# A change to a kernel

A Trainium2 kernel in raw Bass. Each change is traced through the code before it is run; then its result is given, and at the end why.

## The inputs

From the reference program:

~~~python
kernel_name = 'mk_early_fusion_d2_tok_img256_r4_4693ea'
~~~

The reference program's inputs, by name, type and shape:

~~~text
x: float32 [32, 64, 64, 3]
txt: float32 [32, 32, 64]
L0_tok_fc0_w: float32 [3, 32]
L0_tok_fc0_b: float32 [32]
L0_tok_sw0: float32 [32, 32, 20, 20]
L0_tok_cw0: float32 [32, 32]
L0_tok_cb0: float32 [32]
L0_tok_sw1: float32 [32, 32, 20, 20]
L0_tok_cw1: float32 [32, 32]
L0_tok_cb1: float32 [32]
L0_tok_sw2: float32 [32, 32, 20, 20]
L0_tok_cw2: float32 [32, 32]
L0_tok_cb2: float32 [32]
L0_tok_sw3: float32 [32, 32, 20, 20]
L0_tok_cw3: float32 [32, 32]
L0_tok_cb3: float32 [32]
L0_tok_fc1_w: float32 [32, 64]
L0_tok_fc1_b: float32 [64]
L0_tok_fc2_w: float32 [64, 1]
L0_tok_fc2_b: float32 [1]
L0_attn_Q: float32 [8, 64, 64]
L0_attn_E: float32 [8, 64, 64]
L0_ffn_router_w1: float32 [64, 32]
L0_ffn_router_b1: float32 [32]
L0_ffn_router_w2: float32 [32, 6]
L0_ffn_router_b2: float32 [6]
L0_ffn_expert_w1: float32 [6, 64, 64]
L0_ffn_expert_b1: float32 [6, 64]
L0_ffn_expert_w2: float32 [6, 64, 64]
L0_ffn_expert_b2: float32 [6, 64]
L0_ffn_expert_w3: float32 [6, 64, 64]
L0_ffn_expert_b3: float32 [6, 64]
L1_attn_W_fused: float32 [195, 64]
L1_attn_W0: float32 [64, 256]
L1_attn_W1: float32 [256, 64]
L1_attn_P0: float32 [64, 256]
L1_attn_P1: float32 [256, 64]
L1_ffn_gate_w: float32 [64, 8]
L1_ffn_gate_b: float32 [8]
L1_ffn_w1: float32 [8, 64, 256]
L1_ffn_b1: float32 [8, 256]
L1_ffn_w2: float32 [8, 256, 64]
L1_ffn_b2: float32 [8, 64]
~~~

## The kernel

This version passes the check below. Parts that the changes do not touch are left out, as marked.

~~~python
from contextlib import ExitStack
import numpy as np
import concourse.bass as bass
from concourse import mybir
F32 = mybir.dt.float32
ALU = mybir.AluOpType
ACT = mybir.ActivationFunctionType
AX = mybir.AxisListType
NB = 32
NT = 96
DM = 64
TOK = NB * NT
EPS = 1e-5
MAX_LR = 0.1
def bc(ap, *shape):
    return ap.broadcast_to(list(shape))
class Steps:
    def __init__(self, eng, sem, base=0):
        self.eng, self.sem, self.base, self.n = eng, sem, base, 0
    def mark(self, ins):
        ins.then_inc(self.sem, 1)
        self.n += 1
        return self.n
    def link(self, ins):
        self.mark(ins)
        self.eng.wait_ge(self.sem, self.base + self.n)
C = 32
S = 64
# ... lines 29 to 51 left out
        rows = np.array([k * 16 + b * 8 + j for j in range(KJ) for k in range(KG)])
# ... lines 53 to 78 left out
        sb = lambda n, sh: ctx.enter_context(nc.sbuf_tensor("im_" + n, sh, F32))
        sem = lambda n: ctx.enter_context(nc.semaphore("im_" + n))
# ... lines 81 to 99 left out
        zeroed, loaded = sem("zeroed"), sem("loaded")
# ... lines 101 to 125 left out
        w_in, bias_in, xi_in = sem("w_in"), sem("bias_in"), [sem("xi_in0"), sem("xi_in1")]
# ... lines 127 to 397 left out
        ps = ctx.enter_context(nc.psum_tensor(f"ln_ps{turn}", [DM, 4, 512], F32))
        step, var_ready, root_ready, normed = sems["step"], sems["var_ready"], sems["root_ready"], sems["normed"]
        turned, copied_a, copied_v = sems["turned"], sems["copied_a"], sems["copied_v"]
# ... lines 401 to 446 left out
        sb = lambda n, sh: ctx.enter_context(nc.sbuf_tensor(n, sh, F32))
        pb = lambda n, sh: ctx.enter_context(nc.psum_tensor(n, sh, F32))
        sem = lambda n: ctx.enter_context(nc.semaphore(n))
# ... lines 450 to 587 left out
        sb = lambda n, sh: ctx.enter_context(nc.sbuf_tensor("ff_" + n, sh, F32))
        pb = lambda n, sh: ctx.enter_context(nc.psum_tensor("ff_" + n, sh, F32))
        sem = lambda n: ctx.enter_context(nc.semaphore("ff_" + n))
# ... lines 591 to 601 left out
        score = sb("score", [NT, NB, NE])
# ... lines 603 to 616 left out
        step = sem("step")
# ... lines 618 to 748 left out
def best_expert(nc, H, XT, ident, gate_w, gate_b, w1, b1, w2, b2):
# ... lines 750 to 755 left out
    with ExitStack() as ctx:
        sb = lambda n, sh: ctx.enter_context(nc.sbuf_tensor("sw_" + n, sh, F32))
        pb = lambda n, sh: ctx.enter_context(nc.psum_tensor("sw_" + n, sh, F32))
        sem = lambda n: ctx.enter_context(nc.semaphore("sw_" + n))
# ... lines 760 to 764 left out
        pr, score, chosen = sb("pr", [NT, NB, NE]), sb("score", [NT, NB, NE]), sb("chosen", [NT, NB, NE])
# ... lines 766 to 777 left out
        g_rows = sb("g_rows", [NE, 2, N])
# ... lines 779 to 783 left out
        centred, exp_ready, step = sem("centred"), sem("exp_ready"), sem("step")
        ch_ready, turned, taken, counted, g_stored = sem("ch_ready"), sem("turned"), sem("taken"), sem("counted"), sem("g_stored")
# ... lines 786 to 940 left out
FH = 256
NC = 16
NCH = NT // NC
QB = 8
HB = NB // 2
def memory_tensors(nc, ctx):
    sb = lambda n, sh: ctx.enter_context(nc.sbuf_tensor("mem_" + n, sh, F32))
    dr = lambda n, sh: nc.dram_tensor("mem_" + n + "_dram", sh, F32).ap()
    return dict(
        a0=sb("a0", [DM, FH]),
        b0=sb("b0", [128, 2, 2, 128]),
        b0t=sb("b0t", [128, FH]),
        z_base=sb("z_base", [128, 2, NB, NT]),
        w_bs=sb("w_bs", [128, NCH - 1, 4, NT]), g_bs=sb("g_bs", [128, NCH - 1, 4, NT]),
        c_f=sb("c_f", [128, NB, NT]),
        v_y=sb("v_y", [128, HB, NT]),
        w_rows=dr("w_rows", [NT, NCH, NB, NC]),
        g_rows=dr("g_rows", [NT, NCH, NB, NC]),
        w_t=dr("w_t", [NT, TOK]),
        k_t=dr("k_t", [DM, TOK]), q_t=dr("q_t", [DM, TOK]), qc_t=dr("qc_t", [DM, TOK]),
        hist_h=dr("hist_h", [128, 2, NCH, NB, NC]), hist_dz=dr("hist_dz", [128, 2, NCH, NB, NC]),
# ... lines 962 to 964 left out
def memory_setup(nc, M, H, XT, ident, inject, W_fused, W0, W1, P0, P1):
    NQ = 3 * DM
    G = 4
    N = G * NT
    NG = NB // G
    with ExitStack() as ctx:
        sb = lambda n, sh: ctx.enter_context(nc.sbuf_tensor("ms_" + n, sh, F32))
        pb = lambda n, sh: ctx.enter_context(nc.psum_tensor("ms_" + n, sh, F32))
        sem = lambda n: ctx.enter_context(nc.semaphore("ms_" + n))
# ... lines 974 to 978 left out
        sg = sb("sg", [NT, 2, 2, NQ])
        nrm = sb("nrm", [NT, 4, 2 * NB])
        keep, eta, theta, work = sb("keep", [128, NB, NT]), sb("eta", [128, NB, NT]), sb("theta", [128, NB, NT]), sb("work", [128, NB, NT])
# ... lines 982 to 985 left out
        flat = lambda t: t[:, :, :].rearrange("p b t -> p (b t)")
        loaded, turned, taken = sem("loaded"), sem("turned"), sem("taken")
        k_stored = sem("k_stored")
        step, zeroed = sem("step"), sem("zeroed")
        fp_ready = sem("fp_ready")
        gram_read, stored = sem("gram_read"), sem("stored")
# ... lines 992 to 998 left out
        with nc.Block() as block:
            @block.sync
            def _(sp):
# ... lines 1002 to 1014 left out
                sp.wait_ge(made, MADE["rows"])
                sp.dma_start(M["w_rows"].rearrange("t c b s -> t (c b s)"), flat(eta)[0:NT]).then_inc(stored, 16)
                sp.wait_ge(made, MADE["c"])
                sp.dma_start(M["c_now"], flat(keep)).then_inc(stored, 16)
# ... lines 1019 to 1026 stand in the diff
                nc.gpsimd.memset(M["b0"][:, :, :, :], 0.0).then_inc(zeroed, 1)
            @block.tensor
# ... lines 1029 to 1107 left out
            def _(dve):
# ... lines 1109 to 1114 left out
                    ins = V.tensor_tensor(M["b0"][:, :, b2, b2 * DM:(b2 + 1) * DM], w1[:, :, :], p1[:, :, :], ALU.add)
# ... lines 1116 to 1155 left out
                s.link(V.tensor_copy(M["c_f"][:, :, 1:NT], work[:, :, 0:NT - 1]))
# ... lines 1157 to 1166 left out
                for what in range(4):
                    for g in range(NG if what != 2 else NG // 2):
                        dve.wait_ge(turned, n + 1)
                        src = psT[:, n % 4, 0:N]
                        if what < 2:
                            ins = V.tensor_copy((kT, qT)[what][:, g * N:(g + 1) * N], src[0:DM])
                        elif what == 2:
                            ins = V.tensor_copy(M["v_y"][:, g * G:(g + 1) * G, :].rearrange("p b t -> p (b t)"), src)
                        else:
                            ins = V.tensor_copy(by_chunk(eta)[:, g * G:(g + 1) * G], src[0:NT].rearrange("t (b c s) -> t b c s", b=G, s=NC))
# ... lines 1177 to 1192 left out
                V.tensor_tensor(kT[:, :], kT[:, :], flat(M["c_f"])[0:DM], ALU.mult).then_inc(made, 1)
                for m in range(2 * (NCH - 1)):
                    dve.wait_ge(bs_turned, m + 1)
                    V.tensor_copy((M["w_bs"], M["g_bs"])[m % 2][:, m // 2, :, :].rearrange("p q t -> p (q t)"), psT[:, m % 4, 0:4 * NT]).then_inc(bs_ready, 1)
# ... lines 1197 to 1202 stand in the diff
    with ExitStack() as ctx:
        sb = lambda n, sh: ctx.enter_context(nc.sbuf_tensor("sc_" + n, sh, F32))
        sem = lambda n: ctx.enter_context(nc.semaphore("sc_" + n))
# ... lines 1206 to 1236 stand in the diff
        past_y = lambda g: ps[:, 4 + g, 0:2 * QB]
        past_h = lambda g: ps[:, 4 + g, 64:64 + 4 * QB]
# ... lines 1239 to 1249 stand in the diff
        z_ready, sg_ready, h_ready, slope_ready = sem("z_ready"), sem("sg_ready"), sem("h_ready"), sem("slope_ready")
# ... lines 1251 to 1260 stand in the diff
            yield ps[:, 4, 0:2 * GW], lambda w: dy_t[:, c - 1, w, :, :].rearrange(flat), dy_rest[:, :]
        with nc.Block() as block:
            @block.sync
            def _(sp):
# ... lines 1265 to 1267 left out
                for c in range(NCH):
                    def rows(k, t, turn):
# ... lines 1270 to 1286 left out
                for n in range(2):
                    sp.wait_ge(dumped[n], 16 * NCH)
            @block.gpsimd
            def _(pool):
                P = nc.gpsimd
# ... lines 1292 to 1355 stand in the diff
                                dump(c - 1)
                            elif j >= 2:
                                act.wait_ge(turned, 5 * (c - 1) + j + 2)
                            A(parts(0), src, ACT.Copy).then_inc(hi_ready, 1)
                        for j, (src, parts, rest) in enumerate(split_work(c)):
# ... lines 1361 to 1376 stand in the diff
                MM, T = nc.tensor.matmul, nc.tensor.transpose
                pe.wait_ge(ones_in, 48)
                pe.wait_ge(split_ready, 1)
# ... lines 1380 to 1390 stand in the diff
                            mm = T(ps[:, 4, g * 128:(g + 1) * 128], hist_y[:, c - 1, g * QB:(g + 1) * QB, :].rearrange("p b s -> p (b s)"), ident[:, :])
                        mm.then_inc(turned, 1)
                        pe.wait_ge(dz_kept, 2 * c)
                        pe.wait_ge(g_masked, c * NC // 2)
                        for cc in range(c, NCH):
# ... lines 1396 to 1398 left out
                            for a in range(2):
                                for q in range(4):
                                    mm = MM(ps[:, base_bank(cc - c) + a, q * GW:(q + 1) * GW], dz_t[:, q, a * 128:(a + 1) * 128],
                                            g_mask[:, cc - 1, q, :, :].rearrange("p b t -> p (b t)"), start=True, stop=True)
                            mm.then_inc(base_done, 1)
                        pe.wait_ge(split_ready, c + 1)
# ... lines 1405 to 1419 stand in the diff
                                for b2 in range(2):
                                    mm = MM(hh(g), cols[:, b2, :], prod[:, g, a, b2 * GW:(b2 + 1) * GW], start=a + b2 == 0, stop=a + b2 == 2)
                            mm.then_inc(hh_done, 1)
                        def forward_past(g):
# ... lines 1424 to 1439 stand in the diff
                                mm = MM(yy(g)[:, b2 * GW:(b2 + 1) * GW], rows_[:, b2, :], y_prod[:, g, :], start=True, stop=True)
                            mm.then_inc(yy_done, 1)
                        def backward_past(g):
                            if c >= 1:
                                pe.wait_ge(coef_ready, 4 * (t - NC) + 2 + g + 1)
                            if c >= APART:
                                for a in range(2):
                                    for b2 in range(2):
# ... lines 1448 to 1461 stand in the diff
                        forward_past(0)
                        forward_scores(1)
# ... lines 1464 to 1468 left out
            @block.vector
            def _(dve):
# ... lines 1471 to 1477 stand in the diff
                    s.link(V.tensor_tensor(left, x, parts(0), ALU.subtract))
# ... lines 1479 to 1535 stand in the diff
                        else:
                            scaled()
                            dve.wait_ge(step, s.base + s.n)
# ... lines 1539 to 1545 stand in the diff
                            for b2 in range(2):
                                h = slice(b2 * DM, (b2 + 1) * DM)
                                ins = V.scalar_tensor_tensor(rest[h, g, :], past_y(g)[h, b2 * QB:(b2 + 1) * QB], 2.0 / DM, off[h, g, :], ALU.mult, ALU.add)
                        else:
                            ins = V.tensor_copy(rest[:, g, :], off[:, g, :])
# ... lines 1551 to 1567 stand in the diff
                        def first():
                            cf = M["c_f"][:, :, bass.ds(t, 1)].rearrange("p (c b) s -> p c (b s)", c=2)[:, :, QB * g:QB * (g + 1)]
                            V.tensor_tensor(quads(first_part[:, g, :]), quads(first_h(g)), bc(cf.unsqueeze(1), 128, 2, 2, QB), ALU.mult)
# ... lines 1571 to 1573 left out
                        else:
                            first()
# ... lines 1576 to 1584 stand in the diff
                        if c >= 1:
                            dve.wait_ge(past_h_done, 2 * (t - NC) + g + 1)
                            if c >= APART:
                                V.reduce_sum(past_sum[:, g, :].rearrange("p (x b) -> p x b", x=4), past_h3(g).rearrange("p x m b -> p x b m"), AX.X).then_inc(summed, 1)
# ... lines 1589 to 1596 left out
                    if c >= 1:
# ... lines 1598 to 1607 left out
                        def add_base(cc):
                            m = (c - 1) * (2 * NCH - c) // 2 + cc - c
                            dve.wait_ge(base_done, m + 1)
                            for a in range(2):
                                part = M["z_base"][:, a, :, cc * NC:(cc + 1) * NC]
# ... lines 1613 to 1615 left out
                        for j, (src, parts, left) in work:
                            dve.wait_ge(mid_ready, 4 * (c - 1) + j + 1)
                            dve.wait_ge(rest_ready, 4 * (c - 1) + j + 1)
                            ins = V.tensor_tensor(parts(2), left, parts(1), ALU.subtract)
                        ins.then_inc(split_ready, 1)
                        dve.wait_ge(split_ready, c + 1)
                        for cc in range(c + 1, NCH):
                            added = add_base(cc)
# ... lines 1624 to 1630 stand in the diff
                    for g in range(2):
                        V.tensor_copy(quads(z[:, g, :]), base_at(g, c * NC)).then_inc(z_ready, 1)
                    silu(s, 0, c * NC, 0)
                    assert s.n == KP, s.n
                    def one_step(turn, k, i, last):
                        t = c * NC + i
                        s = Steps(dve, step, start + KP + i * ks)
                        silu(s, 1, t, i)
                        output(s, 0, t, k)
                        output_end(s, 0, t, i)
                        if not last:
                            hidden_before(s, 0, t + 1)
                        output(s, 1, t, k)
                        gradient_scores(s, 0, t, k)
                        if not last:
                            hidden_before(s, 1, t + 1)
                        output_end(s, 1, t, i)
                        gradient_chunk(s, 0, t)
                        gradient_scores(s, 1, t, k, (lambda: add_first(s, 0, t), lambda: add_past(s, 0, t)))
                        gradient_end(s, 0, t, i)
                        if not last:
                            dve.wait_ge(dz_ready, 2 * t + 1)
                            hidden(s, 0, t + 1, i, 1 - k, turn + k)
                            silu(s, 0, t + 1, i + 1)
                        gradient_chunk(s, 1, t)
                        add_first(s, 1, t)
                        dve.wait_ge(step, s.base + s.n)
                        add_past(s, 1, t)
                        gradient_end(s, 1, t, i)
                        if not last:
# ... lines 1661 to 1671 stand in the diff
    NR = HB // 2
    with ExitStack() as ctx:
        sb = lambda n, sh: ctx.enter_context(nc.sbuf_tensor("mo_" + n, sh, F32))
        sem = lambda n: ctx.enter_context(nc.semaphore("mo_" + n))
        hist_h, hist_dz = sb("hist_h", [128, 2, NCH, NB, NC]), sb("hist_dz", [128, 2, NCH, NB, NC])
# ... lines 1677 to 1680 left out
        dz, hs = sb("dz", [128, 2, NS, 2, NT]), sb("hs", [128, 2, NS, 2, NT])
# ... lines 1682 to 1685 left out
        sg, hq, hqc = (sb(n, [128, NS, 2, NT]) for n in ("sg", "hq", "hqc"))
        psA = ctx.enter_context(nc.psum_tensor("mo_psA", [128, NS, 512], F32))
        psB = ctx.enter_context(nc.psum_tensor("mo_psB", [128, NS, 512], F32))
# ... lines 1689 to 1826 left out
def early_fusion(nc, out, A):
    with ExitStack() as ctx:
        sb = lambda n, sh: ctx.enter_context(nc.sbuf_tensor(n, sh, F32))
        ident = sb("ident", [128, 128])
# ... lines 1831 to 1862 left out
        with ExitStack() as mem:
            M = memory_tensors(nc, mem)
# ... lines 1865 to 1868 left out
            msb = lambda n, sh: mem.enter_context(nc.sbuf_tensor(n, sh, F32))
            hist_y = msb("hist_y", [128, NCH, HB, NC])
# ... lines 1871 to 1885 left out
    return dict(spectral_constants(), ident=np.eye(128, dtype=np.float32), inject=(-2 * MAX_LR * np.eye(NT)).astype(np.float32),
                cols=half, rows=np.ascontiguousarray(half.transpose(2, 1, 0)), own=np.repeat(np.eye(QB, dtype=np.float32), NC, axis=0))
# ... lines 1888 to 1898 left out
    arrays, A = {}, {}
    tok = lambda n: np.asarray(inputs["L0_tok_" + n])
    four = lambda n: [tok(f"{n}{i}") for i in range(NL)]
# ... lines 1902 to 1905 left out
        A[name] = nc.dram_tensor(f"in_{name}_dram", a.shape, mybir.dt.from_np(a.dtype), kind="ExternalInput").ap()
# ... lines 1907 to 1910 left out
~~~

## The check

Each version is built for the chip and then run in the instruction-level simulator with its race detector on. The run must end, and the outputs must be finite and agree with the reference within bounds. A version can fail by a data race, a semaphore race, a deadlock, NaN or inf, wrong values, a read of memory that it has not written, or a refusal by the build. The simulator fills memory that was never written with NaN and refuses most reads of bytes that still belong to an earlier tile.

## Change 1, to the kernel above

~~~diff
--- before.py
+++ after.py
@@ -1019,8 +1019,11 @@
                 sp.wait_ge(made, MADE["qc"])
                 sp.dma_start(M["qc_t"], fp[0:DM, 0:16, :].rearrange("p a c -> p (a c)")).then_inc(stored, 16)
                 sp.wait_ge(made, MADE["g"])
-                sp.dma_start(M["g_rows"].rearrange("t c b s -> t (c b s)"), flat(theta)[0:NT]).then_inc(stored, 16)
-                sp.wait_ge(stored, 16 * 7)
+                for h in range(2):
+                    for g in range(2):
+                        rows = flat(theta)[0:NT].rearrange("t (c b x) -> t c b x", c=NCH, b=4)[:, :, 2 * h + g, :]
+                        sp.dma_start(M["g_rows"].rearrange("t c (b q) s -> t c b (q s)", b=4)[:, :, 2 * g + h, :], rows).then_inc(stored, 16)
+                sp.wait_ge(stored, 16 * 10)
                 sp.wait_ge(k_stored, 16)
             @block.gpsimd
             def _(pool):
@@ -1197,6 +1200,9 @@
                 dve.wait_ge(bs_ready, 2 * (NCH - 1))
 BF16 = mybir.dt.bfloat16
 PAIRS = ((0, 0), (0, 1), (1, 0), (1, 1), (0, 2), (2, 0))
+def top(x):
+    x = x.bitcast(BF16)
+    return x[(*(slice(None) for _ in x.shape[:-1]), slice(1, None, 2))]
 def memory_scan(nc, M, H_room, hist_y, ident, cols_in, rows_in, own_in):
     GW = QB * NC
     APART = 4
@@ -1206,31 +1212,28 @@
         bf = lambda n, sh: ctx.enter_context(nc.sbuf_tensor("sc_" + n, sh, BF16))
         h_t, dy_t = bf("h_t", [128, NCH - 1, 3, 4, FH]), bf("dy_t", [128, NCH - 1, 3, 2, 128])
         h_f, dy_f = bf("h_f", [128, NCH - 1, 3, 2, NB * NC]), bf("dy_f", [128, NCH - 1, 3, HB * NC])
-        b0_f, b0_t = bf("b0_f", [128, 3, 2, 2, 128]), bf("b0_t", [128, 3, FH])
-        h_now, dy_now = bf("h_now", [128, 2, 3, 4 * QB]), bf("dy_now", [128, 2, 3, 2 * QB])
+        b0_f, b0_t = bf("b0_f", [128, 3, 2, 2, DM]), bf("b0_t", [128, 3, FH])
+        h_now, dy_now = sb("h_now", [128, 2, 3, 4 * QB]), sb("dy_now", [128, 2, 3, 2 * QB])
         dz_t = sb("dz_t", [128, 4, FH])
         hist_h, hist_dz = sb("hist_h", [128, 2, 2, NB, NC]), sb("hist_dz", [128, 2, 2, NB, NC])
         g_mask = sb("g_mask", [128, NCH - 1, 4, QB, NC])
         wm = sb("wm", [128, 2, 2, NCH - 1, 2 * QB])
         own = sb("own", [128, QB])
-        coef, coef_rest = sb("coef", [128, 2, NCH - 1, 2 * QB]), sb("coef_rest", [128, 2, NCH - 1, 2 * QB])
-        coef_y, coef_h = bf("coef_y", [128, 2, 3, NCH - 1, 2 * QB]), bf("coef_h", [128, 2, 3, NCH - 1, 2 * QB])
+        coef_y, coef_h = sb("coef_y", [128, 2, 3, NCH - 1, 2 * QB]), sb("coef_h", [128, 2, 3, NCH - 1, 2 * QB])
         room = H_room[:, :, :].rearrange("p b d -> p (b d)")
         prod, z_prod = (room[:, n * 1024:(n + 1) * 1024].rearrange("p (g a x) -> p g a x", g=2, a=2) for n in range(2))
         dy_rest = sb("dy_rest", [128, 2 * GW])
-        now_rest = sb("now_rest", [128, 2, 4 * QB])
         y_prod = sb("y_prod", [128, 2, GW])
         y_w = sb("y_w", [128, 2, GW])
         w_row = sb("w_row", [128, 2, HB * NC])
         g_row = sb("g_row", [128, 2, NB * NC])
         past_sum, zsum, z_before, z, sg, slope, hs, hg, first_part, dh, dh2 = (sb(n, [128, 2, 4 * QB]) for n in ("past_sum", "zsum", "z_before", "z", "sg", "slope", "hs", "hg", "first_part", "dh", "dh2"))
         pred, off, ysum, rest = (sb(n, [128, 2, QB]) for n in ("pred", "off", "ysum", "rest"))
-        dy_pad = sb("dy_pad", [128, 2, 2, QB])
         cols, rows_ = sb("cols", [128, 2, 128]), sb("rows", [128, 2, 128])
         ps = ctx.enter_context(nc.psum_tensor("sc_ps", [128, 8, 512], F32))
         score_h = lambda g: ps[:, g, 0:(NCH - 1) * 2 * QB].rearrange("p (c j) -> p c j", c=NCH - 1)
         score_y = lambda g: ps[:, g, 128:128 + (NCH - 1) * 2 * QB].rearrange("p (c j) -> p c j", c=NCH - 1)
-        first_y = lambda g: ps[:, g, 256:256 + QB]
+        first_y = lambda g: ps[:, g, 256:256 + 2 * QB]
         first_h = lambda g: ps[:, g, 320:320 + 4 * QB]
         hh = lambda g: ps[:, 2 + g, 0:GW]
         yy = lambda g: ps[:, 2 + g, GW:3 * GW]
@@ -1239,11 +1242,13 @@
         past_h3 = lambda g: ps[:, 4 + g, 64:64 + 12 * QB].rearrange("p (x m b) -> p x m b", x=4, m=3)
         base_bank = lambda n: 6 if n % 2 == 0 else 2
         quads = lambda x: x.rearrange("p (a c b) -> p a c b", a=2, c=2)
-        h_at = lambda x, g, c, i: x[:, :, c % 2, :, bass.ds(i, 1)].rearrange("p a (c b) s -> p a c (b s)", c=2)[:, :, :, QB * g:QB * (g + 1)]
+        h_at = lambda x, g, c, i: x[:, c % 2, :, :, bass.ds(i, 1)].rearrange("p a (c b) s -> p a c (b s)", c=2)[:, :, :, QB * g:QB * (g + 1)]
         y_at = lambda g, c, i: hist_y[:, c, QB * g:QB * (g + 1), bass.ds(i, 1)].rearrange("p b s -> p (b s)")
         cols_at = lambda x, g, t: x[:, QB * g:QB * (g + 1), bass.ds(t, 1)].rearrange("p b s -> p (b s)")
-        chunk = lambda x, a, g, c: x[:, a, c % 2, :, :].rearrange("p (c b) s -> p c b s", c=2)[:, :, QB * g:QB * (g + 1), :]
-        both = lambda x, g, c: x[:, :, c % 2, :, :].rearrange("p a (c b) s -> p a c (b s)", c=2)[:, :, :, GW * g:GW * (g + 1)]
+        upto = lambda x, g, c, n: x[:, c % 2, :, :, 0:n].rearrange("p a (c b) s -> p a c b s", c=2)[:, :, :, QB * g:QB * (g + 1), :]
+        part = lambda x, n: x.rearrange("p (b s) -> p b s", s=NC)[:, :, 0:n]
+        four = lambda x, n: x.rearrange("p a (c b s) -> p a c b s", c=2, s=NC)[:, :, :, :, 0:n]
+        over = lambda x, n: bc(x.rearrange("p (c b s) -> p c b s", c=2, s=NC)[:, :, :, 0:n].unsqueeze(1), 128, 2, 2, QB, n)
         w_in, g_rows_in = [sem("w_in0"), sem("w_in1")], [sem("g_in0"), sem("g_in1")]
         parts_ready, split_ready, hi_ready, rest_ready, mid_ready, dumped = sem("parts_ready"), sem("split_ready"), sem("hi_ready"), sem("rest_ready"), sem("mid_ready"), [sem("dumped0"), sem("dumped1")]
         ones_in, zeroed, step = sem("ones_in"), sem("zeroed"), sem("step")
@@ -1251,10 +1256,10 @@
         scores_done, coef_ready, prod_ready, hh_done, past_y_done = (sem(n) for n in ("scores_done", "coef_ready", "prod_ready", "hh_done", "past_y_done"))
         yw_ready, dy_ready, yprod_ready, yy_done, past_h_done = (sem(n) for n in ("yw_ready", "dy_ready", "yprod_ready", "yy_done", "past_h_done"))
         summed, zprod_ready, dz_ready, pool_step, wm_ready = sem("summed"), sem("zprod_ready"), sem("dz_ready"), sem("pool_step"), sem("wm_ready")
-        turned, h_kept, dz_kept, base_done, base_added, g_masked = (sem(n) for n in ("turned", "h_kept", "dz_kept", "base_done", "base_added", "g_masked"))
+        turned, h_stored, dz_kept, base_done, base_added, g_masked = (sem(n) for n in ("turned", "h_stored", "dz_kept", "base_done", "base_added", "g_masked"))
         def split_work(c):
             s, flat = (c - 1) % 2, "p a x -> p (a x)"
-            slot = hist_h[:, :, s, :, :].rearrange("p a b s -> p a (b s)")
+            slot = hist_h[:, s, :, :, :].rearrange("p a b s -> p a (b s)")
             yield slot, lambda w: h_f[:, c - 1, w, :, :], room[:, 0:1024].rearrange("p (a x) -> p a x", a=2)
             yield (hist_y[:, c - 1, :, :].rearrange(flat), lambda w: dy_f[:, c - 1, w, :], y_prod[:, :, :].rearrange(flat))
             yield (ps[:, 0:2, :].rearrange(flat), lambda w: h_t[:, c - 1, w, :, :].rearrange(flat), room[:, 1024:2048])
@@ -1292,64 +1297,60 @@
                 for t in (hist_h, hist_dz):
                     P.memset(t[:, :, :, :, :], 0.0).then_inc(zeroed, 1)
                 P.memset(hist_y[:, :, :, :], 0.0).then_inc(zeroed, 1)
-                P.memset(dy_pad[:, :, :, :], 0.0).then_inc(zeroed, 1)
                 P.memset(dy_now[:, :, :, :], 0.0).then_inc(zeroed, 1)
-                pool.wait_ge(zeroed, 5)
+                P.memset(y_prod[:, :, :], 0.0).then_inc(zeroed, 1)
+                P.memset(room[:, 0:1024], 0.0).then_inc(zeroed, 1)
+                pool.wait_ge(zeroed, 6)
                 pool.wait_ge(ones_in, 48)
                 for c in range(NCH):
                     pool.wait_ge(g_rows_in[0], (c * NC // 2) * 16 + 16)
                     if c >= 2:
-                        pool.wait_ge(zeroed, 5 + c - 1)
+                        pool.wait_ge(zeroed, 6 + c - 1)
                     def one_step(i, k, last):
-                        t = c * NC + 2 * i + k
+                        t, n = c * NC + i, max(i, 1)
                         if c >= 1:
                             pool.wait_ge(dz_ready, 2 * t - 2)
                             for g in range(2):
                                 ins = P.tensor_tensor(wm[:, k, g, 0:c, :].rearrange("p c (q b) -> p c q b", q=2),
-                                                      bc(M["w_bs"][:, 0:c, :, bass.ds(t, 1)].rearrange("p c (q h) t -> p c q (h t)", q=2)[:, :, :, g:g + 1], 128, c, 2, QB),
+                                                      bc(M["w_bs"][:, 0:c, :, t:t + 1].rearrange("p c (q h) t -> p c q (h t)", q=2)[:, :, :, g:g + 1], 128, c, 2, QB),
                                                       bc(own[:, :].unsqueeze(1).unsqueeze(1), 128, c, 2, QB), ALU.mult)
                                 ins.then_inc(wm_ready, 1)
-                        pool.wait_ge(w_in[k], (c * NC + 2 * i) * 16 + 32)
+                        pool.wait_ge(w_in[k], (t // 2) * 32 + 32)
                         for g in range(2):
                             pool.wait_ge(yprod_ready, 2 * t + g + 1)
-                            P.tensor_tensor(y_w[:, g, :], w_row[:, k, g * GW:(g + 1) * GW],
-                                            hist_y[:, c, g * QB:(g + 1) * QB, :].rearrange("p b s -> p (b s)"), ALU.mult).then_inc(yw_ready, 1)
+                            P.tensor_tensor(part(y_w[:, g, :], n), part(w_row[:, k, g * GW:(g + 1) * GW], n), hist_y[:, c, g * QB:(g + 1) * QB, 0:n], ALU.mult).then_inc(yw_ready, 1)
                         for g in range(2):
                             pool.wait_ge(h_ready, 2 * t + g + 1)
+                            pool.wait_ge(h_stored, 2 * t if i else 2 * t + g + 1)
+                            now = h_now[:, g, 0, :].rearrange("p (a c b) -> p a c b", a=2, c=2).unsqueeze(4)
                             for a in range(2):
-                                ins = P.tensor_tensor(prod[:, g, a, :].rearrange("p (c b s) -> p c b s", c=2, s=NC), chunk(hist_h, a, g, c),
-                                                      bc(hist_h[:, a, c % 2, :, bass.ds(2 * i + k, 1)].rearrange("p (c b) s -> p c b s", c=2)[:, :, QB * g:QB * (g + 1), :], 128, 2, QB, NC), ALU.mult)
+                                ins = P.tensor_tensor(four(prod[:, g, :, :], n)[:, a], upto(hist_h, g, c, n)[:, a], bc(now[:, a], 128, 2, QB, n), ALU.mult)
                             ins.then_inc(prod_ready, 1)
-                            h = h_at(hist_h, g, c, 2 * i + k)
-                            P.tensor_tensor(quads(hg[:, g, :]), h, quads(sg[:, g, :]), ALU.mult)
-                            P.tensor_tensor(quads(hs[:, g, :]), h, quads(sg[:, g, :]), ALU.add).then_inc(pool_step, 1)
+                            P.tensor_tensor(hg[:, g, :], h_now[:, g, 0, :], sg[:, g, :], ALU.mult)
+                            P.tensor_tensor(hs[:, g, :], h_now[:, g, 0, :], sg[:, g, :], ALU.add).then_inc(pool_step, 1)
                             pool.wait_ge(pool_step, 2 * t + g + 1)
                             P.tensor_tensor(slope[:, g, :], hs[:, g, :], hg[:, g, :], ALU.subtract).then_inc(slope_ready, 1)
                         if not last:
-                            pool.wait_ge(g_rows_in[1 - k], (c * NC // 2 + i + k) * 16 + 16)
+                            pool.wait_ge(g_rows_in[1 - k], ((t + 1) // 2) * 16 + 16)
                             for g in range(2):
-                                P.tensor_tensor(z_prod[:, g, :, :].rearrange("p a (c x) -> p a c x", c=2), both(hist_dz, g, c),
-                                                bc(g_row[:, 1 - k, :].rearrange("p (c x) -> p c x", c=2)[:, :, GW * g:GW * (g + 1)].unsqueeze(1), 128, 2, 2, GW), ALU.mult).then_inc(zprod_ready, 1)
-                    with pool.Fori(0, NC // 2 - 1) as i:
-                        for k in range(2):
-                            one_step(i, k, False)
-                    for k in range(2):
-                        one_step(NC // 2 - 1, k, k == 1)
+                                P.tensor_tensor(four(z_prod[:, g, :, :], n), upto(hist_dz, g, c, n), over(g_row[:, 1 - k, 2 * GW * g:2 * GW * (g + 1)], n), ALU.mult).then_inc(zprod_ready, 1)
+                    for i in range(NC):
+                        one_step(i, i % 2, i == NC - 1)
                     if 1 <= c < NCH - 1:
                         pool.wait_ge(dumped[(c - 1) % 2], 32 * ((c - 1) // 2 + 1))
                         pool.wait_ge(turned, 5 * c)
-                        P.memset(hist_dz[:, :, (c + 1) % 2, :, :], 0.0).then_inc(zeroed, 1)
+                        P.memset(hist_dz[:, (c + 1) % 2, :, :, :], 0.0).then_inc(zeroed, 1)
             @block.scalar
             def _(act):
                 A = nc.scalar.activation
                 def dump(c):
                     for n, x in (("h", hist_h), ("dz", hist_dz)):
-                        nc.scalar.dma_start(M["hist_" + n][:, :, c, :, :], x[:, :, c % 2, :, :]).then_inc(dumped[c % 2], 16)
+                        nc.scalar.dma_start(M["hist_" + n][:, :, c, :, :], x[:, c % 2, :, :, :]).then_inc(dumped[c % 2], 16)
                 act.wait_ge(ones_in, 48)
                 for c in range(NCH):
                     if c >= 1:
                         n = 4 * (c - 1)
-                        act.wait_ge(h_ready, 2 * c * NC)
+                        act.wait_ge(h_stored, 2 * c * NC)
                         for j, (src, parts, rest) in enumerate(split_work(c)):
                             if j == 1:
                                 act.wait_ge(dz_ready, 2 * c * NC)
@@ -1361,16 +1362,21 @@
                             act.wait_ge(rest_ready, n + j + 1)
                             A(parts(1), rest, ACT.Copy).then_inc(mid_ready, 1)
                         act.wait_ge(base_done, c * (2 * NCH - 1 - c) // 2)
+                    if c >= 2:
+                        act.wait_ge(dumped[c % 2], 32 * (c // 2))
                     with act.Fori(0, NC // 2) as i:
                         for k in range(2):
                             for g in range(2):
                                 act.wait_ge(z_ready, 2 * (c * NC + 2 * i + k) + g + 1)
                                 A(sg[:, g, :], z[:, g, :], ACT.Sigmoid).then_inc(sg_ready, 1)
+                                act.wait_ge(h_ready, 2 * (c * NC + 2 * i + k) + g + 1)
+                                A(h_at(hist_h, g, c, 2 * i + k), quads(h_now[:, g, 0, :]), ACT.Copy).then_inc(h_stored, 1)
                         if c < NCH - 1:
                             A(g_mask[:, c:NCH - 1, :, bass.ds(i, 1), :].rearrange("p c q b t -> p c q (b t)"),
                               M["g_bs"][:, c, :, (c + 1) * NC:NT].rearrange("p q (c t) -> p c q t", t=NC), ACT.Copy,
                               scale=own[:, bass.ds(i, 1)]).then_inc(g_masked, 1)
                 act.wait_ge(dz_ready, 2 * NT)
+                act.wait_ge(h_stored, 2 * NT)
                 dump(NCH - 1)
             @block.tensor
             def _(pe):
@@ -1380,11 +1386,12 @@
                 for c in range(NCH):
                     if c >= 1:
                         pe.wait_ge(dz_ready, 2 * c * NC)
+                        pe.wait_ge(h_stored, 2 * c * NC)
                         for n, x in ((2, hist_dz), (0, hist_h)):
                             for q in range(4):
                                 for a in range(2):
                                     mm = T(ps[:, n + q // 2, (q % 2 * 2 + a) * 128:(q % 2 * 2 + a + 1) * 128],
-                                           x[:, a, (c - 1) % 2, q * QB:(q + 1) * QB, :].rearrange("p b s -> p (b s)"), ident[:, :])
+                                           x[:, (c - 1) % 2, a, q * QB:(q + 1) * QB, :].rearrange("p b s -> p (b s)"), ident[:, :])
                                 if q % 2 == 1:
                                     mm.then_inc(turned, 1)
                         for g in range(2):
@@ -1405,15 +1412,15 @@
                     with pe.Fori(0, NC) as i:
                         t = c * NC + i
                         def forward_scores(g):
-                            now = lambda a, b2, m: h_now[:, g, m, (2 * a + b2) * QB:(2 * a + b2 + 1) * QB]
+                            now = lambda a, b2, m: top(h_now[:, g, m, (2 * a + b2) * QB:(2 * a + b2 + 1) * QB])
                             pe.wait_ge(parts_ready, 4 * t + g + 1)
                             for cc in range(c):
                                 for b2 in range(2):
                                     for n, (a, (w, m)) in enumerate((a, p) for a in range(2) for p in PAIRS):
                                         MM(score_h(g)[:, cc, b2 * QB:(b2 + 1) * QB], h_f[:, cc, w, a, (2 * b2 + g) * GW:(2 * b2 + g + 1) * GW], now(a, b2, m),
                                            start=n == 0, stop=n == 11)
-                            for n, (a, b2, (w, m)) in enumerate((a, b2, p) for a in range(2) for b2 in range(2) for p in PAIRS):
-                                mm = MM(first_y(g), b0_f[:, w, a, b2, :], now(a, b2, m), start=n == 0, stop=n == 23)
+                            for n, (a, (w, m)) in enumerate((a, p) for a in range(2) for p in PAIRS):
+                                mm = MM(first_y(g), b0_f[:, w, a, :, :].rearrange("p c m -> p (c m)"), top(h_now[:, g, m, 2 * a * QB:2 * (a + 1) * QB]), start=n == 0, stop=n == 11)
                             mm.then_inc(scores_done, 1)
                             pe.wait_ge(prod_ready, 2 * t + g + 1)
                             for a in range(2):
@@ -1424,16 +1431,16 @@
                             if c >= 1:
                                 pe.wait_ge(coef_ready, 4 * (t - NC) + g + 1)
                                 for n, (cc, (w, m)) in enumerate((cc, p) for cc in range(c) for p in PAIRS):
-                                    mm = MM(past_y(g), dy_t[:, cc, w, g, :], coef_y[:, g, m, cc, :], start=n == 0, stop=n == 6 * c - 1)
+                                    mm = MM(past_y(g), dy_t[:, cc, w, g, :], top(coef_y[:, g, m, cc, :]), start=n == 0, stop=n == 6 * c - 1)
                                 mm.then_inc(past_y_done, 1)
                         def backward_scores(g):
                             pe.wait_ge(parts_ready, 4 * t + 2 + g + 1)
                             for cc in range(c):
                                 for n, (w, m) in enumerate(PAIRS):
-                                    MM(score_y(g)[:, cc, :], dy_f[:, cc, w, g * GW:(g + 1) * GW], dy_now[:, g, m, :], start=n == 0, stop=n == 5)
+                                    MM(score_y(g)[:, cc, :], dy_f[:, cc, w, g * GW:(g + 1) * GW], top(dy_now[:, g, m, :]), start=n == 0, stop=n == 5)
                             for a in range(2):
                                 for n, (w, m) in enumerate(PAIRS):
-                                    mm = MM(first_h(g)[:, a * 2 * QB:(a + 1) * 2 * QB], b0_t[:, w, a * 128:(a + 1) * 128], dy_now[:, g, m, :], start=n == 0, stop=n == 5)
+                                    mm = MM(first_h(g)[:, a * 2 * QB:(a + 1) * 2 * QB], b0_t[:, w, a * 128:(a + 1) * 128], top(dy_now[:, g, m, :]), start=n == 0, stop=n == 5)
                             mm.then_inc(scores_done, 1)
                             pe.wait_ge(yprod_ready, 2 * t + g + 3)
                             for b2 in range(2):
@@ -1448,14 +1455,14 @@
                                         for cc in range(c):
                                             for w in range(3):
                                                 mm = MM(past_h3(g)[:, 2 * a + b2, 0:3 - w, :], h_t[:, cc, w, 2 * b2 + g, a * 128:(a + 1) * 128],
-                                                        coef_h[:, g, 0:3 - w, cc, b2 * QB:(b2 + 1) * QB], start=cc + w == 0, stop=True, skip_group_check=True)
+                                                        top(coef_h[:, g, 0:3 - w, cc, b2 * QB:(b2 + 1) * QB]), start=cc + w == 0, stop=True, skip_group_check=True)
                                 mm.then_inc(past_h_done, 1)
                             elif c >= 1:
                                 for a in range(2):
                                     for b2 in range(2):
                                         o = (2 * a + b2) * QB
                                         for n, (cc, (w, m)) in enumerate((cc, p) for cc in range(c) for p in PAIRS):
-                                            mm = MM(past_h(g)[:, o:o + QB], h_t[:, cc, w, 2 * b2 + g, a * 128:(a + 1) * 128], coef_h[:, g, m, cc, b2 * QB:(b2 + 1) * QB],
+                                            mm = MM(past_h(g)[:, o:o + QB], h_t[:, cc, w, 2 * b2 + g, a * 128:(a + 1) * 128], top(coef_h[:, g, m, cc, b2 * QB:(b2 + 1) * QB]),
                                                     start=n == 0, stop=n == 6 * c - 1)
                                 mm.then_inc(past_h_done, 1)
                         forward_scores(0)
@@ -1471,7 +1478,7 @@
                 V = nc.vector
                 V.sem_inc(yprod_ready, 2)
                 s = Steps(dve, step)
-                for parts, x, left in ((lambda w: b0_f[:, w, :, :, :].rearrange("p a c m -> p (a c m)"), M["b0"][:, :, :, :].rearrange("p a c m -> p (a c m)"), room[:, 0:512]),
+                for parts, x, left in ((lambda w: b0_f[:, w, :, :, :], bc(M["b0"][:, :, 0:1, 0:DM], 128, 2, 2, DM), room[:, 1280:1536].rearrange("p (a c m) -> p a c m", a=2, c=2)),
                                        (lambda w: b0_t[:, w, :], M["b0t"][:, :], room[:, 1024:1024 + FH])):
                     s.link(V.tensor_copy(parts(0), x))
                     V.tensor_tensor(parts(1), x, parts(0), ALU.subtract)
@@ -1479,57 +1486,54 @@
                     s.link(V.tensor_tensor(parts(2), left, parts(1), ALU.subtract))
                 V.sem_inc(split_ready, 1)
                 K0 = s.n
-                dve.wait_ge(zeroed, 5)
-                KS, KP, K1, KL = 38, 2, 10, 8
+                dve.wait_ge(zeroed, 6)
+                KS, KP, K1, KL = 36, 1, 10, 7
                 for c in range(NCH):
                     base_at = lambda g, t: M["z_base"][:, :, :, bass.ds(t, 1)].rearrange("p a (c b) s -> p a c (b s)", c=2)[:, :, :, QB * g:QB * (g + 1)]
                     def hidden_before(s, g, t):
                         dve.wait_ge(zprod_ready, 2 * (t - c - 1) + g + 1)
-                        s.link(V.reduce_sum(zsum[:, g, :], z_prod[:, g, :, :].rearrange("p a (b s) -> p (a b) s", s=NC), AX.X))
+                        n = max(t - c * NC - 1, 1)
+                        s.link(V.reduce_sum(zsum[:, g, :], z_prod[:, g, :, :].rearrange("p a (b s) -> p (a b) s", s=NC)[:, :, 0:n], AX.X))
                         s.mark(V.tensor_tensor(quads(z_before[:, g, :]), quads(zsum[:, g, :]), base_at(g, t), ALU.add))
                     def hidden(s, g, t, i, k, turn):
                         dve.wait_ge(g_rows_in[k], turn * 16 + 16)
-                        weight = g_row[:, k, :].rearrange("p (b s) -> p b s", s=NC)[:, :, bass.ds(i, 1)].rearrange("p (c b) s -> p c (b s)", c=2)[:, :, QB * g:QB * (g + 1)]
+                        weight = g_row[:, k, 2 * GW * g:2 * GW * (g + 1)].rearrange("p (b s) -> p b s", s=NC)[:, :, i:i + 1].rearrange("p (c b) s -> p c (b s)", c=2)
                         s.link(V.tensor_tensor(quads(zsum[:, g, :]), h_at(hist_dz, g, c, i), bc(weight.unsqueeze(1), 128, 2, 2, QB), ALU.mult))
                         V.tensor_tensor(z[:, g, :], z_before[:, g, :], zsum[:, g, :], ALU.add).then_inc(z_ready, 1)
                     def weigh(s, parts, score, g, k, beside=()):
                         beside = [*beside, *[lambda: None] * 3]
-                        hi, mid, lo = (parts[:, g, w, 0:c, :] for w in range(3))
-                        full, rest = coef[:, g, 0:c, :], coef_rest[:, g, 0:c, :]
-                        V.tensor_tensor(hi, score(g)[:, 0:c, :], wm[:, k, g, 0:c, :], ALU.mult)
+                        full, rest, lo = (parts[:, g, w, 0:c, :] for w in range(3))
                         s.mark(V.tensor_tensor(full, score(g)[:, 0:c, :], wm[:, k, g, 0:c, :], ALU.mult))
                         beside[0]()
                         dve.wait_ge(step, s.base + s.n)
-                        V.tensor_tensor(mid, full, hi, ALU.subtract)
-                        s.mark(V.tensor_tensor(rest, full, hi, ALU.subtract))
+                        s.mark(V.tensor_tensor(rest, full, top(full), ALU.subtract))
                         beside[1]()
                         dve.wait_ge(step, s.base + s.n)
-                        V.tensor_tensor(lo, rest, mid, ALU.subtract).then_inc(coef_ready, 1)
+                        V.tensor_tensor(lo, rest, top(rest), ALU.subtract).then_inc(coef_ready, 1)
                         beside[2]()
                     def silu(s, g, t, i):
                         dve.wait_ge(sg_ready, 2 * t + g + 1)
-                        V.tensor_tensor(h_at(hist_h, g, c, i), quads(z[:, g, :]), quads(sg[:, g, :]), ALU.mult).then_inc(h_ready, 1)
-                        hi, mid, lo = (h_now[:, g, w, :] for w in range(3))
-                        V.tensor_tensor(hi, z[:, g, :], sg[:, g, :], ALU.mult).then_inc(step, 1)
-                        s.n += 1
-                        dve.wait_ge(step, s.base + s.n)
+                        full, rest, lo = (h_now[:, g, w, :] for w in range(3))
+                        if t >= 1:
+                            dve.wait_ge(h_stored, 2 * t + g - 1)
+                        V.tensor_tensor(full, z[:, g, :], sg[:, g, :], ALU.mult).then_inc(h_ready, 1)
                         dve.wait_ge(h_ready, 2 * t + g + 1)
-                        V.tensor_tensor(quads(mid), h_at(hist_h, g, c, i), quads(hi), ALU.subtract)
-                        s.link(V.tensor_tensor(quads(now_rest[:, g, :]), h_at(hist_h, g, c, i), quads(hi), ALU.subtract))
-                        V.tensor_tensor(lo, now_rest[:, g, :], mid, ALU.subtract).then_inc(parts_ready, 1)
+                        s.link(V.tensor_tensor(rest, full, top(full), ALU.subtract))
+                        V.tensor_tensor(lo, rest, top(rest), ALU.subtract).then_inc(parts_ready, 1)
                     def output(s, g, t, k):
                         dve.wait_ge(scores_done, 4 * t + g + 1)
                         def scaled():
                             for b2 in range(2):
                                 h, o = slice(b2 * DM, (b2 + 1) * DM), b2 * HB + g * QB
-                                ins = V.scalar_tensor_tensor(pred[h, g, :], first_y(g)[h], 2.0 / DM, M["c_f"][h, o:o + QB, bass.ds(t, 1)].rearrange("p b s -> p (b s)"), ALU.mult, ALU.mult)
+                                ins = V.scalar_tensor_tensor(pred[h, g, :], first_y(g)[h, b2 * QB:(b2 + 1) * QB], 2.0 / DM, M["c_f"][h, o:o + QB, bass.ds(t, 1)].rearrange("p b s -> p (b s)"), ALU.mult, ALU.mult)
                             s.mark(ins)
                         def minus_v():
                             s.mark(V.scalar_tensor_tensor(off[:, g, :], cols_at(M["v_y"], g, t), -2.0 / DM, pred[:, g, :], ALU.mult, ALU.add))
                         def this_chunk():
                             dve.wait_ge(hh_done, 2 * t + g + 1)
                             dve.wait_ge(yw_ready, 2 * t + g + 1)
-                            s.mark(V.tensor_tensor(y_prod[:, g, :], hh(g), y_w[:, g, :], ALU.mult))
+                            n = max(t - c * NC, 1)
+                            s.mark(V.tensor_tensor(part(y_prod[:, g, :], n), part(hh(g), n), part(y_w[:, g, :], n), ALU.mult))
                         if c >= 1:
                             dve.wait_ge(wm_ready, 2 * (t - NC) + g + 1)
                             weigh(s, coef_y, score_h, g, k, (scaled, minus_v, this_chunk))
@@ -1539,7 +1543,7 @@
                             minus_v()
                             this_chunk()
                         dve.wait_ge(step, s.base + s.n)
-                        s.link(V.reduce_sum(ysum[:, g, :], y_prod[:, g, :].rearrange("p (b s) -> p b s", s=NC), AX.X))
+                        s.link(V.reduce_sum(ysum[:, g, :], part(y_prod[:, g, :], max(t - c * NC, 1)), AX.X))
                     def output_end(s, g, t, i):
                         if c >= 1:
                             dve.wait_ge(past_y_done, 2 * (t - NC) + g + 1)
@@ -1551,17 +1555,14 @@
                         s.link(ins)
                         for b2 in range(2):
                             h = slice(b2 * DM, (b2 + 1) * DM)
-                            V.scalar_tensor_tensor(dy_pad[h, g, b2, :], ysum[h, g, :], 2.0 / DM, rest[h, g, :], ALU.mult, ALU.add)
                             V.scalar_tensor_tensor(dy_now[h, g, 0, b2 * QB:(b2 + 1) * QB], ysum[h, g, :], 2.0 / DM, rest[h, g, :], ALU.mult, ALU.add)
                         V.scalar_tensor_tensor(y_at(g, c, i), ysum[:, g, :], 2.0 / DM, rest[:, g, :], ALU.mult, ALU.add).then_inc(dy_ready, 1)
                         dve.wait_ge(dy_ready, 2 * t + g + 1)
-                        full = dy_pad[:, g, :, :].rearrange("p c b -> p (c b)")
-                        V.tensor_tensor(dy_now[:, g, 1, :], full, dy_now[:, g, 0, :], ALU.subtract)
-                        s.mark(V.tensor_tensor(now_rest[:, g, 0:2 * QB], full, dy_now[:, g, 0, :], ALU.subtract))
-                        V.tensor_tensor(y_prod[:, g, :].rearrange("p (b s) -> p b s", s=NC), y_w[:, g, :].rearrange("p (b s) -> p b s", s=NC),
-                                        bc(hist_y[:, c, QB * g:QB * (g + 1), bass.ds(i, 1)], 128, QB, NC), ALU.mult).then_inc(yprod_ready, 1)
+                        s.mark(V.tensor_tensor(dy_now[:, g, 1, :], dy_now[:, g, 0, :], top(dy_now[:, g, 0, :]), ALU.subtract))
+                        n = max(i, 1)
+                        V.tensor_tensor(part(y_prod[:, g, :], n), part(y_w[:, g, :], n), bc(hist_y[:, c, QB * g:QB * (g + 1), i:i + 1], 128, QB, n), ALU.mult).then_inc(yprod_ready, 1)
                         dve.wait_ge(step, s.base + s.n)
-                        V.tensor_tensor(dy_now[:, g, 2, :], now_rest[:, g, 0:2 * QB], dy_now[:, g, 1, :], ALU.subtract).then_inc(parts_ready, 1)
+                        V.tensor_tensor(dy_now[:, g, 2, :], dy_now[:, g, 1, :], top(dy_now[:, g, 1, :]), ALU.subtract).then_inc(parts_ready, 1)
                     def gradient_scores(s, g, t, k, beside=()):
                         dve.wait_ge(scores_done, 4 * t + 2 + g + 1)
                         beside = [*beside, *[lambda: None] * 2]
@@ -1576,9 +1577,10 @@
                             beside[1]()
                     def gradient_chunk(s, g, t):
                         dve.wait_ge(yy_done, 2 * t + g + 1)
-                        s.link(V.tensor_tensor(prod[:, g, :, :].rearrange("p a (c x) -> p a c x", c=2), both(hist_h, g, c),
-                                               bc(yy(g).rearrange("p (c x) -> p c x", c=2).unsqueeze(1), 128, 2, 2, GW), ALU.mult))
-                        s.link(V.reduce_sum(dh[:, g, :], prod[:, g, :, :].rearrange("p a (b s) -> p (a b) s", s=NC), AX.X))
+                        n = max(t - c * NC, 1)
+                        dve.wait_ge(h_stored, 2 * t if t > c * NC else 2 * t + g + 1)
+                        s.link(V.tensor_tensor(four(prod[:, g, :, :], n), upto(hist_h, g, c, n), over(yy(g), n), ALU.mult))
+                        s.link(V.reduce_sum(dh[:, g, :], prod[:, g, :, :].rearrange("p a (b s) -> p (a b) s", s=NC)[:, :, 0:n], AX.X))
                     def add_first(s, g, t):
                         s.mark(V.tensor_tensor(dh2[:, g, :], dh[:, g, :], first_part[:, g, :], ALU.add))
                     def add_past(s, g, t):
@@ -1624,7 +1626,7 @@
                         dve.wait_ge(base_added, added)
                     if c >= 2:
                         dve.wait_ge(dumped[c % 2], 32 * (c // 2))
-                        dve.wait_ge(zeroed, 5 + c - 1)
+                        dve.wait_ge(zeroed, 6 + c - 1)
                     ks = KS if c >= 1 else KS - K1
                     start = K0 + (0 if c == 0 else NC * (KS - K1) - KL + KP + (c - 1) * (NC * KS - KL + KP))
                     s = Steps(dve, step, start)
@@ -1661,11 +1663,8 @@
                             dve.wait_ge(dz_ready, 2 * t + 2)
                             hidden(s, 1, t + 1, i, 1 - k, turn + k)
                         assert s.n == ks - (KL if last else 0), s.n
-                    with dve.Fori(0, NC // 2 - 1) as j:
-                        for k in range(2):
-                            one_step(c * NC // 2 + j, k, 2 * j + k, False)
-                    for k in range(2):
-                        one_step(c * NC // 2 + NC // 2 - 1, k, NC - 2 + k, k == 1)
+                    for i in range(NC):
+                        one_step((c * NC + i) // 2, i % 2, i, i == NC - 1)
                     dve.wait_ge(dz_ready, 2 * (c + 1) * NC)
 def memory_outputs(nc, M, H, hist_y, ident):
     NS = 4
~~~

### Trace

1. The hunks in order.
 - memory_setup: the `g_rows` store becomes four DMAs, and the `stored` target goes from 16*7 to 16*10.
 - `top()`: an fp32 view as its high bf16 halves.
 - Buffers: `b0_f` is halved; `h_now`, `dy_now`, `coef_y` and `coef_h` become fp32; `coef`, `coef_rest`, `now_rest` and `dy_pad` go; `first_y` is 16 wide.
 - Views: `hist_h`/`hist_dz` are indexed slot first; `upto`, `part`, `four` and `over` are new.
 - `h_kept` becomes `h_stored`.
 - Pool: six memsets, unrolled steps, prefixes of length n.
 - ACT: stores `h_now` into `hist_h`.
 - PE: `top` operands and a merged `first_y`.
 - DVE: new `silu`, `weigh` and `output_end`, step constants, unrolled loop.

2. `g_rows` store. Source quarter `2*h+g` is 8 batches of 16, so x=128; it goes to quarter `2*g+h`. Both sides are [96,6,128]. Row layout becomes (g, half, batch, s), and `g_row[:, k, 2*GW*g:2*GW*(g+1)]` reads 256 elements as (c b s), which matches. Six other DMAs plus four give 10. Any other reader of `M["g_rows"]`, as in memory_outputs, sits in left-out lines.

3. Does `first_y` keep its values? Old line 1114 writes the same `w1+p1` block for each b2 at `b2*DM`. The new source `M["b0"][:, :, 0:1, 0:DM]` repeats the b2=0 block. The matmul gives 128 rows by 16 columns, and `first_y(g)[h, b2*QB:(b2+1)*QB]` picks the diagonal blocks. Columns 256..271 stay below `first_h` at 320. The groups use one start and 12 matmuls, stop at n=11. Values agree.

4. Does truncation lose precision? `top` takes odd bf16 elements, the high halves. `full - top(full)` is exact and leaves about 16 bits, the next piece about 8. Three pieces cover 24 bits. Matmul operands stay bf16 on both sides. Odd bf16 starts are 2-byte aligned, and the Trainium skill's SBUF page allows element-aligned starts. Last dims are contiguous before the bitcast.

5. Step counts. `silu` now marks once instead of twice, so two per step go: 38 to 36. KP is one `silu(0)`: 1. The last step drops two `hidden_before` (4), two `hidden` (2) and one `silu` (1): 7. `weigh` still marks twice; `output_end` still has one link and one mark. The start formula uses the same constants, so waits and asserts fit.

6. Turn indices. For t=17 (c=1, i=1): turn=8, k=1, the next row waits `g_rows_in[0]` at 9*16+16; the Pool uses (18//2)*16+16, equal. `w_in[1]` waits 8*32+32; the old form gave (16+0)*16+32=288, equal.

7. Who orders `hist_h`? ACT writes it after `h_ready` 2t+g+1. At i=0 the Pool and the DVE wait `h_stored` 2t+g+1 and read slot 0. At i=5 they read 0..4 and wait 2t, all stores through t-1. At i=15 they read 0..14. An ACT store into slot i may run beside these reads, but the elements are disjoint. PE, splitting and dump wait `h_stored` 2*c*NC; the final dump waits 2*NT. Every read has its wait.

8. Overwriting. In chunk c, ACT reuses a slot after `dumped[c % 2]` 32*(c//2). PE transposes of that slot ended before `turned` was met for j=2 a chunk earlier, and the DVE remainder read ended before `rest_ready`. Closed.

9. Can `h_now` be overwritten early? `silu(t,g)` waits `h_stored` 2t+g-1, the store of (t-1,g). PE readers ended at `scores_done` 4(t-1)+g+1; Pool `prod` at `hh_done`. `hg` and `hs` precede `slope_ready`; the wait in `gradient_end` is in left-out lines, but the derivative is consumed there. For the printed lines nothing else reads it but the `rest` and `lo` subtractions of `silu` itself.

10. Deadlock. ACT per group: `z_ready`, sigmoid, `h_ready`, copy. `h_ready` needs only `sg_ready` and the previous store. `silu(1,t)` at the step's start needs the second sigmoid, which follows the first store; that store needs `silu(0,t)`, issued earlier. No cycle. At t=0 the `h_stored` wait is skipped.

11. Are the prefixes enough? `y_w` was nonzero only for s<i, since `hist_y` starts zero and slot i is written after `yw_ready`. At i=0, n=1 reads a zero. `hist_dz` slot 0 is zero at i=0 too, and its memset for c>=2 is `zeroed` 6+c-1. `hidden_before` uses n=max(t-c*NC-1,1) for t+1, equal to the Pool's max(i,1). Sums agree.

12. Stale tails. PE reads whole `prod` and `y_prod`. The Pool zeroes `room[:, 0:1024]` and `y_prod`; the DVE waits `zeroed` 6, and its setup remainders use 1024..1535, disjoint. PE meets `y_prod` after `yprod_ready`, `prod` after `prod_ready`. Later chunks find finite remainders there, and only columns below n are consumed. `z_prod` tails are never read. `dy_now` off-diagonal zeros replace `dy_pad`.

13. Operand shapes. `upto` has free dims [2,2,8,n], four of them. The Trainium skill's DVE state page calls tensor_tensor three 3-D patterns. With slot first, a steps 512 and c steps 256, so they fold to [4,8,n]; `prod` and `z_prod` step 256 and 128 and fold as well; `over` steps 0,128,16,1 and folds c with b to [2,16,n]. Each fits if dims are merged at lowering; the Trainium skill does not say whether the builder merges. No printed line refuses it. Pool operands `h_now`, `hist_h` and `g_row` are SBUF; PSUM `yy` is read by the DVE only, one PSUM input.

14. `weigh` and `output_end`: `rest` reads `full` after a step wait, `lo` reads `rest` after the next. `dy_now` part 0 is visible through `dy_ready`. PE readers of `coef_y` at t-1 ended at `past_y_done`, of `coef_h` at `past_h_done`.

15. Space. Coefs +1920-1280, `h_now`/`dy_now` +576, removals -384, `b0_f` -1536: about 700 bytes less.

16. No fault is met on the printed lines. The riskiest access is the four-dim `upto` read, whose layout was arranged to fold, with `h_stored` closing its order. A hidden reader of the permuted `g_rows` comes next. The forecast is a pass.

Verdict before the run: it passes the check (chance of passing: 77 in 100).

### Result

The version passed the check. It also gave the right result on a Trainium2 chip.

## Why change 1 passed

A near version failed with a data race:

~~~text
RaceCondition: Single-core race (core 0)
READ(sc_hist_h) without proper synchronization with prior op WRITE(sc_hist_h) which is Activation instruction #1033, but this READ is only synchronized with Activation instructions through #1032. The current op is SDMA packets on HWDGE queue of Activation (qActDynamicHW) engines 0,1,2,3,4,5,6,7,8,9,10,11,12,13,14,15 (#21 on engine 0).
Prior Instruction I-11574 : ACT Activation out=[dt.float32@sc_hist_h_set:R[Activation_tmp_11572][[2048, 128], [256, 4], [16, 8]]] in=[dt.float32@sc_h_now_set+96:[[192, 128], [1, 32]], 0, 1, 0] func=ActivationFunctionType.Copy  update:S[sc_h_stored]++1
[cut]
~~~

From that version to this one:

~~~diff
--- before.py
+++ after.py
@@ -1377,4 +1377,5 @@
                               scale=own[:, bass.ds(i, 1)]).then_inc(g_masked, 1)
                 act.wait_ge(dz_ready, 2 * NT)
+                act.wait_ge(h_stored, 2 * NT)
                 dump(NCH - 1)
             @block.tensor
~~~

The weakest place is the final `dump(NCH - 1)`. Before the change, DVE's `silu` wrote `hist_h`, and `dz_ready` came from a later point in DVE's chain. Now ACT writes it with `A(h_at(hist_h, g, c, 2 * i + k), quads(h_now[:, g, 0, :]), ACT.Copy)`, and ACT also issues the DMA that reads it.

Being earlier on ACT's queue does not mean the copy has landed. The Trainium skill's PSUM page says the sequencer waits only for dispatch of prior engine instructions, not their completion.

`dz_ready, 2 * NT` does not cover the last copy. At t=95 the printed `h_stored` waits in the Pool, in `silu(1, 95)` and in `gradient_chunk` all stop at 190. The stores of that step raise the count to 191 and 192. The store for 191 stands before the g=1 sigmoid on ACT, and `silu(1, 95)` waits for that sigmoid's `sg_ready`; the store for 192 has nothing behind it that DVE waits for.

The near version lacked `act.wait_ge(h_stored, 2 * NT)`. Its message names the pair: the ACT copy #1033, reading `sc_h_now_set+96` (the g=1 part), against DMA #21's read of `sc_hist_h`. ACT was known complete only through #1032, likely the g=1 sigmoid, which `sg_ready` covers. The wait for 192 supplies the missing edge.

The earlier dumps follow `act.wait_ge(h_stored, 2 * c * NC)`, so only the last dump needed its own line.

The trace in hindsight. The forecast was right. Step 7 decided it, with "the final dump waits 2*NT"; it did not show that `dz_ready` alone leaves the last store, count 192, uncovered, which the near run supplies. Step 3 misnumbers a line, since the `M["b0"]` write is line 1115, not 1114. Step 9 rested on a left-out wait in `gradient_end`, and step 2 left later readers of `g_rows` in left-out lines. Step 13 doubted whether the builder merges dims. The build accepts the operands, and the message prints a four-wide `[256, 4]` for the ACT store, so a and c do fold there. The pass and the chip result settle these doubts for this kernel. Step 16 ranked the `upto` shape as riskiest, above the dump.

To carry over. When a buffer's writer moves to another engine, recheck every DMA that reads it, including the one after the last loop trip and one issued by the new writer itself: the old semaphore may no longer imply that the last write finished.
